# A change to a kernel

A Trainium2 kernel in raw Bass. Each change is traced through the code before it is run; then its result is given, and at the end why.

## The inputs

From the reference program:

~~~python
kernel_name = 'mk_adj_preln_d4_adj_r2_6878c0'
~~~

The reference program's inputs, by name, type and shape:

~~~text
x: float32 [128, 128, 128]
adj: float32 [128, 128, 128]
nodemask: float32 [128, 128]
L0_gnn_weight: float32 [256, 128]
L0_gnn_bias: float32 [128]
L1_gnn_weight: float32 [5, 128, 128]
L1_gnn_w_ih: float32 [384, 128]
L1_gnn_w_hh: float32 [384, 128]
L1_gnn_b_ih: float32 [384]
L1_gnn_b_hh: float32 [384]
L2_gnn_gamma: float32 [128]
L2_gnn_beta: float32 [128]
L2_gnn_W_self: float32 [128, 128]
L2_gnn_W_neigh: float32 [128, 128]
L3_gnn_eps: float32 [1]
L3_gnn_W1: float32 [128, 256]
L3_gnn_b1: float32 [256]
L3_gnn_W2: float32 [256, 128]
L3_gnn_b2: float32 [128]
~~~

## The kernel

This version passes the check below. Parts that the changes do not touch are left out, as marked.

~~~python
from contextlib import ExitStack
import concourse.bass as bass
from concourse import mybir
from concourse.alu_op_type import AluOpType as ALU
F32 = mybir.dt.float32
F16 = mybir.dt.float16
I32 = mybir.dt.int32
ACT = mybir.ActivationFunctionType
AX = mybir.AxisListType.X
P = 128
GRAPHS = 128
GB = 4
RING = 4
NG = GRAPHS // GB
W = GB * P
# ... lines 16 to 26 left out
NQ = NG // SLOTS
def after(eng, sem, value):
    if not (isinstance(value, int) and value <= 0):
        eng.wait_ge(sem, value)
def staggered(eng, stages):
    head = max(lag for lag, _ in stages) + RING
    head += -head % RING
    def plain(t):
        for lag, stage in stages:
            if 0 <= t - lag < NG:
                stage((t - lag) // RING, (t - lag) % RING)
    for t in range(head):
        plain(t)
    with eng.Fori(0, (NG - head) // RING) as i:
        for u in range(RING):
            for lag, stage in stages:
                k = head + u - lag
                stage(i + k // RING, k % RING)
    for t in range(NG, NG + head - RING):
        plain(t)
def dma_count(q, b, back):
    return (b - back) % RING, 16 * (q + (b - back) // RING + 1)
def cols(tile, g, j=None):
    return tile[:, bass.ds(g * W, W)] if j is None else tile[:, bass.ds(g * W + j * P, P)]
def graphs(ap):
    return ap.rearrange("p (b d) -> p b d", b=GB)
def prepare(nc, c):
    with ExitStack() as ctx:
        sb = lambda name, shape, dt=F32: ctx.enter_context(nc.sbuf_tensor(name, shape, dt))
# ... lines 56 to 65 left out
        fold = [ctx.enter_context(nc.psum_tensor(f"fold{l}", [P, W], F32)) for l in range(LAYERS)]
# ... lines 67 to 71 left out
        def _(sp):
            for dst, src in ((msgT[:], c["msgT_in"].rearrange("l k c -> k l c")), (ihT[:], c["ihT_in"]),
                             (wide[:, LAYERS, :], c["hhT_in"]), (bih[:], c["bih_in"]), (bhh[:], c["bhh_in"]),
                             (c["mask"][:], c["mask_in"])):
                sp.dma_start(dst, src).then_inc(loaded, 16)
        @block.gpsimd
        def _(pool):
            nc.gpsimd.memset(c["ident"][:], 0.0).then_inc(ident0, 1)
            pool.wait_ge(ident0, 1)
            nc.gpsimd.affine_select(out=c["ident"][:], in_=c["ident"][:], compare_op=ALU.not_equal, fill=1.0,
                                    base=0, pattern=[[-1, P]], channel_multiplier=1).then_inc(ident_ok, 1)
            pool.wait_ge(extremes, 2)
            nc.gpsimd.partition_all_reduce(ext_all[:], ext[:], P,
                                           bass.bass_isa.ReduceOp.absmax).then_inc(spread, 1)
# ... lines 86 to 92 left out
        def _(dve):
            count = [0]
            def linked(ins):
                count[0] += 1
                ins.then_inc(link, 1)
                dve.wait_ge(link, count[0])
            nc.vector.memset(c["minus_half"][:], -0.5)
            nc.vector.memset(c["ones"][:], 1.0)
# ... lines 101 to 115 left out
            nc.vector.tensor_scalar(c["gscale"][:], top[:, 0:1], 1.0 / (SW * SH), None, ALU.mult)
            nc.vector.tensor_scalar(c["bhn"][:], bhh[:, 2:3], wscale[:], SH, ALU.mult, ALU.mult)
            nc.vector.tensor_tensor(c["brz"][:], bih[:, 0:2], bhh[:, 0:2], ALU.add)
            nc.vector.tensor_copy(c["bin"][:], bih[:, 2:3])
            hi, lo = (c[n][:].rearrange("p l e -> p (l e)") for n in ("w_hi", "w_lo"))
            linked(nc.vector.tensor_scalar(hi, flat, wscale[:], None, ALU.mult))
            nc.vector.scalar_tensor_tensor(lo, flat, wscale[:], hi, ALU.mult, ALU.subtract).then_inc(done, 1)
            dve.wait_ge(done, 1)
def statistics(nc, dve, x_of, stats, stats_done, mv, moments_done, var, var_ready, nth):
    def raw():
        for j in range(GB):
            last = nc.vector.bn_stats(stats[:, j, :], x_of(j))
        last.then_inc(stats_done, 1)
    def moments():
        dve.wait_ge(stats_done, nth)
        nc.vector.nop(nofuse=True)
        for j in range(GB):
            last = nc.vector.bn_aggr(mv[:, j, :], stats[:, j, :])
        last.then_inc(moments_done, 1)
    def variance():
        dve.wait_ge(moments_done, nth)
        nc.vector.tensor_scalar(var, mv[:, :, 1], LN_EPS, None, ALU.add).then_inc(var_ready, 1)
    return raw, moments, variance
def per_node(ap):
    return ap.to_broadcast([P, GB, P])
def layer0(nc, c):
    x, adjT, pattern, sums = c["x"], c["adjT"], c["pattern"], c["sums"]
    with ExitStack() as ctx:
        sb = lambda name, shape, dt=F32: ctx.enter_context(nc.sbuf_tensor(name, shape, dt))
        sem = lambda name: ctx.enter_context(nc.semaphore(name))
        ring = lambda name, n, shape, dt=F32: [sb(f"l0_{name}{b}", shape, dt) for b in range(n)]
        ps = lambda name, shape: ctx.enter_context(nc.psum_tensor(name, shape, F32))
# ... lines 148 to 157 stand in the diff
        var = ring("var", 2, [P, GB])
        rstd = ring("rstd", RING, [P, GB])
# ... lines 160 to 178 stand in the diff
            sp.dma_start(bias[:], c["l0_b_in"].rearrange("p (b d) -> p b d", b=GB)).then_inc(w_loaded, 16)
            def load(q, b):
                g = RING * q + b
                after(sp, stats_done, g - 3)
# ... lines 183 to 189 stand in the diff
                  .then_inc(adj_loaded[b], 16)
            def keep(q, b):
                g = RING * q + b
# ... lines 193 to 199 stand in the diff
        def _(pool):
            def centre(q, b):
                g = RING * q + b
# ... lines 203 to 216 stand in the diff
                g = RING * q + b
                return statistics(nc, dve, lambda j: cols(x, g, j), stats[b % 2], stats_done, mv[b % 2],
                                  moments_done, var[b % 2][:], var_ready, g + 1)
            def raw(q, b):
                g = RING * q + b
                dve.wait_ge(x_loaded[b], dma_count(q, b, 0)[1])
                after(dve, centred, g - 1)
                of(q, b)[0]()
            def binary(q, b):
                g = RING * q + b
# ... lines 227 to 233 stand in the diff
                  .then_inc(row_done, 1)
            def inverse(q, b):
                dve.wait_ge(row_done, RING * q + b + 1)
# ... lines 237 to 247 stand in the diff
            def close(q, b):
                g = RING * q + b
# ... lines 250 to 257 stand in the diff
            def scale(q, b):
                g = RING * q + b
# ... lines 260 to 266 stand in the diff
                g = RING * q + b
                act.wait_ge(rows_turned, g + 1)
                after(act, first_done, g - 1)
                nc.scalar.activation(hT[b % 2][:], psH[:], ACT.Relu).then_inc(hT_done, 1)
                act.wait_ge(adj_turned, g + 1)
                after(act, second_done, g - 1)
                before, count = dma_count(q, b, 2)
                after(act, kept[before], count)
                nc.scalar.activation(aT[b % 2][:], psA[:], ACT.Copy).then_inc(aT_done, 1)
            def products(q, b):
# ... lines 277 to 290 stand in the diff
                g = RING * q + b
                pe.wait_ge(adj_loaded[b], dma_count(q, b, 0)[1])
                after(pe, aT_done, g)
                for j in range(GB):
                    last = nc.tensor.transpose(psA[:, j, :], adj[b][:, j, :], c["ident"][:])
                last.then_inc(adj_turned, 1)
# ... lines 297 to 304 stand in the diff
                after(pe, own_done, g - 1)
                for j in range(GB):
# ... lines 307 to 329 stand in the diff
    with ExitStack() as ctx:
        sb = lambda name, shape, dt=F32: ctx.enter_context(nc.sbuf_tensor(name, shape, dt))
        sem = lambda name: ctx.enter_context(nc.semaphore(name))
        ps = lambda name: ctx.enter_context(nc.psum_tensor(name, [P, W], F32))
        state = [sb(f"state{j}", [P, W]) for j in range(SLOTS)]
        state_hi = [sb(f"state_hi{j}", [P, W], F16) for j in range(SLOTS)]
        state_lo = [sb(f"state_lo{j}", [P, W], F16) for j in range(SLOTS)]
        node_hi = [sb(f"node_hi{b}", [P, W], F16) for b in range(2)]
        node_lo = [sb(f"node_lo{b}", [P, W], F16) for b in range(2)]
        agg_hi = [sb(f"agg_hi{b}", [P, W], F16) for b in range(2)]
        agg_lo = [sb(f"agg_lo{b}", [P, W], F16) for b in range(2)]
        cand = [sb(f"cand{b}", [P, W]) for b in range(2)]
        zgate = [sb(f"zgate{b}", [P, W]) for b in range(2)]
        diff = sb("diff", [P, W])
        rows = sb("rows", [P, W])
        stats = sb("l1_stats", [P, GB, 6])
        mv = sb("l1_mv", [P, GB, 2])
        var = sb("l1_var", [P, GB])
        rstd = sb("l1_rstd", [P, GB])
        psT = [ps(f"psT{b}") for b in range(2)]
        psQ = [ps(f"psQ{b}") for b in range(2)]
        psR, psZ, psI, psH = ps("psR"), ps("psZ"), ps("psI"), ps("psHn")
        (r_ready, z_ready, i_ready, h_ready, r_done, z_done, reset_done, pre_done, n_done, diff_done,
         gated, state_new) = (sem(n) for n in (
             "r_ready z_ready i_ready h_ready r_done z_done reset_done pre_done n_done diff_done "
             "gated state_new").split())
        (turned, node_hi_done, node_ready, agg_ready, agg_hi_done, agg_split, state_hi_done,
         state_ready) = (sem(n) for n in (
             "turned node_hi_done node_ready agg_ready agg_hi_done agg_split state_hi_done state_ready").split())
        (stats_done, moments_done, var_ready, rstd_ready, centred, rows_ready, out_turned, out_done) = (
            sem("l1_" + n) for n in (
                "stats_done moments_done var_ready rstd_ready centred rows_ready out_turned out_done").split())
        no_sum_done, sums_safe, roots_done = sem("no_sum_done"), sem("sums_safe"), sem("roots_done")
        block = ctx.enter_context(nc.Block())
        def place(q, k):
# ... lines 365 to 367 left out
            busy = not isinstance(group, int) or 0 <= group < NG
            return busy, since % QUAD < SLOTS, group, since % QUAD // SLOTS
        def steps_before(q, k):
            if isinstance(q, int):
# ... lines 372 to 381 left out
        def enters(q, k, by):
            busy, new, group, _ = place(q, k + by)
            return busy and new, group
        @block.tensor
        def _(pe):
            def gate(bank, gate_at, layer, hi, lo, start, stop):
                w_at = bass.ts(gate_at, P)
# ... lines 389 to 391 left out
            def turn(bank, src):
                for j in range(GB):
                    last = nc.tensor.transpose(bank[:, bass.ts(j, P)], src[:, bass.ts(j, P)], c["ident"][:])
                return last
            def transposes(q, k):
                busy, new, group, _ = place(q, k)
                b = k % 2
                if new:
                    left = group - SLOTS
                    if not (isinstance(left, int) and left < 0):
# ... lines 402 to 404 left out
                        turn(psT[b], state[k % SLOTS]).then_inc(out_turned, 1)
                    if busy:
                        pe.wait_ge(rows_ready, group + 1)
                        after(pe, node_ready, steps_before(q, k))
                        turn(psT[1 - b], rows).then_inc(turned, 1)
                elif busy:
# ... lines 411 to 414 left out
                    if past == 1 or isinstance(q, int):
                        pe.wait_ge(state_hi_done, steps_before(q, k - past + 1))
                    if past == 2 or isinstance(q, int):
                        after(pe, out_done, started - SLOTS + 1)
                    turn(psT[b], state[k % SLOTS]).then_inc(turned, 1)
            def aggregate(q, k):
                busy, _, group, _ = place(q, k)
                if not busy:
# ... lines 423 to 426 left out
                for j in range(GB):
                    at = bass.ts(j, P)
                    nc.tensor.matmul(psQ[b][:, at], node_hi[b][:, at], cols(pattern, group, j),
                                     start=True, stop=False)
                    last = nc.tensor.matmul(psQ[b][:, at], node_lo[b][:, at], cols(pattern, group, j),
                                            start=False, stop=True)
                last.then_inc(agg_ready, 1)
            def step(q, k):
                busy, _, _, layer = place(q, k)
                slot, b = k % SLOTS, k % 2
                before, this = steps_before(q, k), steps_before(q, k + 1)
                hi, lo = state_hi[slot][:], state_lo[slot][:]
                if busy:
                    pe.wait_ge(state_ready, this)
# ... lines 441 to 443 left out
                    gate(psH, N_, LAYERS, hi, lo, True, True).then_inc(h_ready, 1)
# ... lines 445 to 447 left out
                if busy:
                    pe.wait_ge(agg_split, this)
                    gate(psR, R_, layer, agg_hi[b][:], agg_lo[b][:], False, True).then_inc(r_ready, 1)
                    after(pe, pre_done, before)
                    gate(psI, N_, layer, agg_hi[b][:], agg_lo[b][:], True, True).then_inc(i_ready, 1)
                aggregate(q, k + 1)
                if busy:
# ... lines 455 to 459 left out
        def _(act):
            def node_high(q, k):
                busy, new, group, _ = place(q, k)
                if not busy:
# ... lines 464 to 467 left out
                else:
                    act.wait_ge(turned, steps_before(q, k + 1))
                after(act, agg_ready, steps_before(q, k - 1))
                nc.scalar.activation(node_hi[b][:], rows[:] if new else psT[b][:], ACT.Copy, scale=SH)\
                  .then_inc(node_hi_done, 1)
            def first_state(q, k):
                if enters(q, k, 0)[0]:
                    slot, b = k % SLOTS, k % 2
                    act.wait_ge(turned, steps_before(q, k + 1))
                    nc.scalar.activation(state[slot][:], psT[1 - b][:], ACT.Copy)
                    nc.scalar.activation(state_hi[slot][:], psT[1 - b][:], ACT.Copy, scale=SH)\
                      .then_inc(state_hi_done, 1)
            def aggregate_hi(q, k):
                if place(q, k)[0]:
                    b = k % 2
                    act.wait_ge(agg_ready, steps_before(q, k + 1))
                    after(act, z_ready, steps_before(q, k - 1))
                    nc.scalar.activation(agg_hi[b][:], psQ[b][:], ACT.Copy).then_inc(agg_hi_done, 1)
            def step(q, k):
                busy = place(q, k)[0]
                b = k % 2
                before, this = steps_before(q, k), steps_before(q, k + 1)
                node_high(q, k + 2)
                if busy:
                    act.wait_ge(r_ready, this)
                    after(act, state_new, steps_before(q, k - 1))
                    nc.scalar.activation(cand[b][:], psR[:], ACT.Sigmoid, bias=c["brz"][:, 0:1],
                                         scale=c["gscale"][:]).then_inc(r_done, 1)
                aggregate_hi(q, k + 1)
                if busy:
                    act.wait_ge(z_ready, this)
# ... lines 499 to 508 stand in the diff
                    act.wait_ge(state_new, before)
# ... lines 510 to 515 stand in the diff
            aggregate_hi(0, 0)
            quads(act, step)
        @block.gpsimd
        def _(pool):
            def root(group):
                pool.wait_ge(var_ready, group + 1)
                after(pool, rows_ready, group)
                nc.gpsimd.tensor_tensor(rstd[:], var[:], c["minus_half"][:], ALU.pow).then_inc(rstd_ready, 1)
            def centre(q, k, group):
                last_start = steps_before(q, k - STAGGER + 1)
                after(pool, turned, last_start)
                after(pool, node_ready, last_start)
                nc.gpsimd.tensor_tensor(graphs(rows[:]), graphs(cols(x, group)), per_node(mv[:, :, 0:1]),
                                        ALU.subtract).then_inc(centred, 1)
            def root_of_sums(q, part):
                at = sums[:, bass.ds(q * 2 * GB * SLOTS + part * GB, GB)]
                nc.gpsimd.tensor_tensor(at, at, c["minus_half"][:], ALU.pow).then_inc(roots_done, 1)
            def step(q, k):
                busy = place(q, k)[0]
                slot, b = k % SLOTS, k % 2
                before, this = steps_before(q, k), steps_before(q, k + 1)
                if busy:
                    pool.wait_ge(n_done, this)
                    after(pool, state_new, before)
                    nc.gpsimd.tensor_tensor(diff[:], state[slot][:], cand[b][:], ALU.subtract)\
                      .then_inc(diff_done, 1)
                    pool.wait_ge(diff_done, this)
                    pool.wait_ge(z_done, this)
                    nc.gpsimd.tensor_tensor(diff[:], diff[:], zgate[b][:], ALU.mult).then_inc(gated, 1)
                if enters(q, k, ROOT_AHEAD)[0]:
                    root(enters(q, k, ROOT_AHEAD)[1])
                if enters(q, k, CENTRE_AHEAD)[0]:
                    centre(q, k + CENTRE_AHEAD, enters(q, k, CENTRE_AHEAD)[1])
                if k % STAGGER in (1, 2) and k < QUAD:
                    root_of_sums(q, 2 * (k // STAGGER) + k % STAGGER - 1)
            for j in range(2):
                root(j)
                centre(0, STAGGER * j, j)
# ... lines 554 to 557 left out
        def _(dve):
            def of(group):
                return statistics(nc, dve, lambda j: cols(x, group, j), stats, stats_done, mv,
                                  moments_done, var[:], var_ready, group + 1)
            def raw(group):
                after(dve, moments_done, group)
                of(group)[0]()
            def moments(group):
                after(dve, centred, group)
                raw_, moments_, variance_ = of(group)
# ... lines 568 to 570 left out
            def make_rows(group):
                dve.wait_ge(centred, group + 1)
                dve.wait_ge(rstd_ready, group + 1)
                for j in range(GB):
                    last = nc.vector.tensor_scalar(rows[:, bass.ts(j, P)], rows[:, bass.ts(j, P)],
                                                   rstd[:, j:j + 1], 0.0, ALU.mult, ALU.max)
                last.then_inc(rows_ready, 1)
            def node_low(q, k):
                busy, new, _, _ = place(q, k)
                if busy:
# ... lines 581 to 585 left out
                slot = k % SLOTS
                dve.wait_ge(state_hi_done, steps_before(q, k + 1))
                nc.vector.scalar_tensor_tensor(state_lo[slot][:], state[slot][:], SH, state_hi[slot][:],
                                               ALU.mult, ALU.subtract).then_inc(state_ready, 1)
            def aggregate_low(q, k):
                if place(q, k)[0]:
                    b = k % 2
                    dve.wait_ge(agg_hi_done, steps_before(q, k + 1))
                    nc.vector.tensor_tensor(agg_lo[b][:], psQ[b][:], agg_hi[b][:], ALU.subtract)\
                       .then_inc(agg_split, 1)
            def leave(group, b):
                dve.wait_ge(out_turned, group + 1)
                for j in range(GB):
                    last = nc.vector.scalar_tensor_tensor(
                        cols(x, group, j), psT[b][:, bass.ts(j, P)],
                        c["mask"][:, bass.ds(group * GB + j, 1)], cols(x, group, j), ALU.mult, ALU.add)
                last.then_inc(out_done, 1)
            def update(q, k):
                if place(q, k)[0]:
                    dve.wait_ge(gated, steps_before(q, k + 1))
                    nc.vector.tensor_tensor(state[k % SLOTS][:], cand[k % 2][:], diff[:], ALU.add)\
                      .then_inc(state_new, 1)
            def step(q, k):
                busy = place(q, k)[0]
                b = k % 2
                this = steps_before(q, k + 1)
                node_low(q, k + 2)
                if busy:
                    dve.wait_ge(r_done, this)
                    dve.wait_ge(h_ready, this)
# ... lines 616 to 626 stand in the diff
                busy3, new3, _, _ = place(q, k + 3)
                if busy3 and not new3:
                    state_low(q, k + 3)
                if new2 and not (isinstance(group2, int) and group2 < SLOTS):
                    leave(group2 - SLOTS, b)
                for by, prepare_group in ((RAW_AHEAD, raw), (MOMENTS_AHEAD, moments), (ROWS_AHEAD, make_rows)):
                    if enters(q, k, by)[0]:
                        prepare_group(enters(q, k, by)[1])
            nc.vector.tensor_scalar(no_sum[:], sums[:], 0.0, None, ALU.is_equal).then_inc(no_sum_done, 1)
            raw(0)
            moments(0)
            dve.wait_ge(no_sum_done, 1)
            nc.vector.tensor_tensor(sums[:], sums[:], no_sum[:], ALU.add).then_inc(sums_safe, 1)
            make_rows(0)
            raw(1)
            moments(1)
            node_low(0, 0)
            state_low(0, 0)
            aggregate_low(0, 0)
            quads(dve, step)
            dve.wait_ge(out_done, NG)
def layer2(nc, c):
    x, adjT, sums = c["x"], c["adjT"], c["sums"]
    with ExitStack() as ctx:
        sb = lambda name, shape, dt=F32: ctx.enter_context(nc.sbuf_tensor(name, shape, dt))
        sem = lambda name: ctx.enter_context(nc.semaphore(name))
        ring = lambda name, n, shape, dt=F32: [sb(f"l2_{name}{b}", shape, dt) for b in range(n)]
        ps = lambda name, shape: ctx.enter_context(nc.psum_tensor(name, shape, F32))
        wcat = sb("l2_wcat", [P, 2, P])
        gb = sb("l2_gb", [P, 2])
        has_sum = sb("l2_has_sum", [P, NG * 2 * GB])
        rows = ring("rows", RING, [P, GB, P])
        xn = ring("xn", 2, [P, GB, P])
        aS = ring("aS", 2, [P, GB, P])
        xnT = ring("xnT", 2, [P, GB, P])
        u = ring("u", 2, [P, GB, P])
        own = ring("own", RING, [P, GB, P])
        pre = ring("pre", RING, [P, GB, P])
        soft = ring("soft", RING, [P, GB, P])
        stats = ring("stats", 2, [P, GB, 6])
        mv = ring("mv", 2, [P, GB, 2])
        var = ring("var", 2, [P, GB])
        rstd = ring("rstd", RING, [P, GB])
        stats2 = ring("stats2", 2, [P, GB, 6])
        mv2 = ring("mv2", RING, [P, GB, 2])
        var2 = ring("var2", 2, [P, GB])
        rstd2 = ring("rstd2", RING, [P, GB])
        psX = [ps(f"l2_psX{b}", [P, GB, P]) for b in range(2)]
        ps1 = [ps(f"l2_ps1{b}", [P, GB, 2 * P]) for b in range(2)]
        ps2 = [ps(f"l2_ps2{b}", [P, GB, P]) for b in range(2)]
        (w_loaded, w_link, w_ready, stats_done, moments_done, var_ready, rstd_ready, centred, rows_ready,
         stats2_done, moments2_done, var2_ready, rstd2_ready, xn_ready, aS_ready, xn_turned, xnT_done,
         first_done, u_done, own_done, second_done, pre_done, abs_done, exp_done, log_done, soft_done,
         x_done) = (
            sem("l2_" + n) for n in (
                "w_loaded w_link w_ready stats_done moments_done var_ready rstd_ready centred rows_ready "
                "stats2_done moments2_done var2_ready rstd2_ready xn_ready aS_ready xn_turned xnT_done "
                "first_done u_done own_done second_done pre_done abs_done exp_done log_done soft_done "
                "x_done").split())
        block = ctx.enter_context(nc.Block())
        @block.sync
        def _(sp):
            sp.dma_start(wcat[:, 0, :], c["l2_ws_in"]).then_inc(w_loaded, 16)
            sp.dma_start(wcat[:, 1, :], c["l2_wn_in"]).then_inc(w_loaded, 16)
            sp.dma_start(gb[:], c["l2_gb_in"]).then_inc(w_loaded, 16)
        @block.gpsimd
        def _(pool):
            def centre(q, b):
# ... lines 695 to 699 left out
                nc.gpsimd.tensor_tensor(rows[b][:], graphs(cols(x, g)), per_node(mv[b % 2][:, :, 0:1]),
# ... lines 701 to 706 left out
            def scale_adj(q, b):
                g = RING * q + b
                after(pool, second_done, g - 1)
                inner = sums[:, bass.ds(g * 2 * GB, GB)].rearrange("p (j o) -> p j o", o=1)
                nc.gpsimd.tensor_tensor(aS[b % 2][:], graphs(cols(adjT, g)), per_node(inner), ALU.mult)\
                  .then_inc(aS_ready, 1)
            def add(q, b):
                g = RING * q + b
                pool.wait_ge(soft_done, g + 1)
                nc.gpsimd.tensor_tensor(graphs(cols(x, g)), graphs(cols(x, g)), soft[b][:], ALU.add)\
                  .then_inc(x_done, 1)
            pool.wait_ge(w_ready, 1)
            staggered(pool, [(8, add), (3, scale_adj), (0, centre), (1, root2)])
            pool.wait_ge(x_done, NG)
        @block.vector
        def _(dve):
            def of_x(q, b):
                g = RING * q + b
                return statistics(nc, dve, lambda j: cols(x, g, j), stats[b % 2], stats_done, mv[b % 2],
# ... lines 726 to 729 left out
            def raw(q, b):
# ... lines 731 to 745 left out
            def outer(q, b):
                g = RING * q + b
                dve.wait_ge(second_done, g + 1)
                dve.wait_ge(own_done, g + 1)
                for j in range(GB):
                    last = nc.vector.scalar_tensor_tensor(pre[b][:, j, :], ps2[b % 2][:, j, :],
                                                          sums[:, bass.ds(g * 2 * GB + GB + j, 1)],
                                                          own[b][:, j, :], ALU.mult, ALU.add)
                last.then_inc(pre_done, 1)
            def finish(q, b):
# ... lines 756 to 758 left out
                nc.vector.scalar_tensor_tensor(flat(soft[b]), flat(pre[b]), 0.0, flat(soft[b]),
# ... lines 760 to 764 left out
            nc.vector.tensor_tensor(sums[:], sums[:], has_sum[:], ALU.mult).then_inc(w_link, 1)
            dve.wait_ge(w_link, 2)
            outer_part = sums[:].rearrange("p (g t j) -> p g t j", t=2, j=GB)[:, :, 1, :]
            nc.vector.tensor_scalar(outer_part, outer_part, -1.0, None, ALU.mult).then_inc(w_ready, 1)
            dve.wait_ge(w_ready, 1)
            staggered(dve, [(7, finish), (0, raw), (2, norm), (0, lambda q, b: of_x(q, b)[1]()), (5, outer),
# ... lines 771 to 773 left out
        def _(act):
            def scale(q, b):
# ... lines 776 to 778 left out
                for j in range(GB):
                    last = nc.scalar.activation(rows[b][:, j, :], rows[b][:, j, :], ACT.Relu,
                                                scale=rstd[b][:, j:j + 1])
                last.then_inc(rows_ready, 1)
            def turned(q, b):
                g = RING * q + b
                act.wait_ge(xn_turned, g + 1)
                after(act, first_done, g - 1)
                nc.scalar.activation(xnT[b % 2][:], psX[b % 2][:], ACT.Identity, bias=gb[:, 1:2],
                                     scale=gb[:, 0:1]).then_inc(xnT_done, 1)
            def products(q, b):
                g = RING * q + b
                act.wait_ge(first_done, g + 1)
                after(act, second_done, g - 1)
                nc.scalar.activation(u[b % 2][:], ps1[b % 2][:, :, P:2 * P], ACT.Copy).then_inc(u_done, 1)
                after(act, pre_done, g - 3)
                nc.scalar.activation(own[b][:], ps1[b % 2][:, :, 0:P], ACT.Copy).then_inc(own_done, 1)
            def magnitude(q, b):
                g = RING * q + b
                act.wait_ge(pre_done, g + 1)
                after(act, x_done, g - 3)
                nc.scalar.activation(soft[b][:], pre[b][:], ACT.Abs).then_inc(abs_done, 1)
            def exponential(q, b):
                act.wait_ge(abs_done, RING * q + b + 1)
                nc.scalar.activation(soft[b][:], soft[b][:], ACT.Exp, scale=-1.0).then_inc(exp_done, 1)
            def logarithm(q, b):
                act.wait_ge(exp_done, RING * q + b + 1)
                nc.scalar.activation(soft[b][:], soft[b][:], ACT.Ln, bias=1.0).then_inc(log_done, 1)
            nc.scalar.preload_act_table_set("natural_log_exp_and_others")
            act.wait_ge(w_loaded, 48)
            staggered(act, [(6, magnitude), (1, scale), (6, exponential), (3, products), (6, logarithm),
                            (2, turned)])
        @block.tensor
        def _(pe):
            def turn(q, b):
# ... lines 814 to 816 left out
                for j in range(GB):
                    last = nc.tensor.transpose(psX[b % 2][:, j, :], xn[b % 2][:, j, :], c["ident"][:])
                last.then_inc(xn_turned, 1)
            def first(q, b):
                g = RING * q + b
                pe.wait_ge(xnT_done, g + 1)
                after(pe, own_done, g - 1)
                for j in range(GB):
                    last = nc.tensor.matmul(ps1[b % 2][:, j, :], xnT[b % 2][:, j, :],
                                            wcat[:].rearrange("k t o -> k (t o)"), start=True, stop=True)
                last.then_inc(first_done, 1)
            def second(q, b):
                g = RING * q + b
                pe.wait_ge(u_done, g + 1)
                pe.wait_ge(aS_ready, g + 1)
                after(pe, pre_done, g - 1)
                for j in range(GB):
                    last = nc.tensor.matmul(ps2[b % 2][:, j, :], aS[b % 2][:, j, :], u[b % 2][:, j, :],
                                            start=True, stop=True)
                last.then_inc(second_done, 1)
            pe.wait_ge(w_ready, 1)
            staggered(pe, [(4, second), (3, first), (2, turn)])
def layer3(nc, c):
    x, adjT = c["x"], c["adjT"]
    HID = 2
    with ExitStack() as ctx:
        sb = lambda name, shape, dt=F32: ctx.enter_context(nc.sbuf_tensor(name, shape, dt))
        sem = lambda name: ctx.enter_context(nc.semaphore(name))
        ring = lambda name, n, shape, dt=F32: [sb(f"l3_{name}{b}", shape, dt) for b in range(n)]
        ps = lambda name, shape: ctx.enter_context(nc.psum_tensor(name, shape, F32))
# ... lines 847 to 852 left out
        rows = ring("rows", RING, [P, GB, P])
        aI = ring("aI", RING, [P, GB, P])
        gT = ring("gT", 2, [P, W])
        hid = ring("hid", 2, [P, HID, W])
        out = ring("out", RING, [P, GB, P])
        stats = ring("stats", 2, [P, GB, 6])
        mv = ring("mv", RING, [P, GB, 2])
        var = ring("var", 2, [P, GB])
        rstd = ring("rstd", RING, [P, GB])
        psG = [ps(f"l3_psG{b}", [P, W]) for b in range(2)]
        psA = [ps(f"l3_psA{b}", [P, HID, W]) for b in range(2)]
        psO = [ps(f"l3_psO{b}", [P, GB, P]) for b in range(2)]
        stored = [sem(f"l3_stored{b}") for b in range(RING)]
        (w_loaded, eps_ready, loop_ready, stats_done, moments_done, var_ready, rstd_ready, normed, rows_ready,
         aI_ready, mixed, gT_done, hidden, hid_done, projected, summed, out_ready) = (
            sem("l3_" + n) for n in (
                "w_loaded eps_ready loop_ready stats_done moments_done var_ready rstd_ready normed rows_ready "
                "aI_ready mixed gT_done hidden hid_done projected summed out_ready").split())
        block = ctx.enter_context(nc.Block())
        @block.sync
        def _(sp):
            for dst, src in ((w1[:], c["l3_w1_in"].rearrange("k (t o) -> k t o", t=HID)),
# ... lines 875 to 877 left out
                sp.dma_start(dst, src).then_inc(w_loaded, 16)
            def store(q, b):
                g = RING * q + b
                sp.wait_ge(out_ready, g + 1)
                sp.dma_start(c["out"][bass.ts(g, GB)].rearrange("b n d -> n b d"), out[b][:])\
                  .then_inc(stored[b], 16)
            staggered(sp, [(0, store)])
            for b in range(RING):
                sp.wait_ge(stored[b], 16 * NG // RING)
        @block.gpsimd
        def _(pool):
# ... lines 889 to 893 left out
            def loops(q, b):
                g = RING * q + b
                after(pool, mixed, g - 3)
                nc.gpsimd.tensor_tensor(aI[b][:], graphs(cols(adjT, g)), self_loop[:], ALU.add)\
                  .then_inc(aI_ready, 1)
            def bias(q, b):
# ... lines 900 to 903 left out
            staggered(pool, [(7, bias), (0, root), (1, loops)])
        @block.vector
        def _(dve):
            def of_x(q, b):
                g = RING * q + b
                return statistics(nc, dve, lambda j: cols(x, g, j), stats[b % 2], stats_done, mv[b],
                                  moments_done, var[b % 2][:], var_ready, g + 1)
            def raw(q, b):
                after(dve, rstd_ready, RING * q + b - 1)
                of_x(q, b)[0]()
            def norm(q, b):
# ... lines 915 to 917 left out
                for j in range(GB):
                    last = nc.vector.tensor_scalar(rows[b][:, j, :], cols(x, g, j), mv[b][:, j, 0:1],
# ... lines 920 to 924 left out
            def finish(q, b):
                g = RING * q + b
                dve.wait_ge(projected, g + 1)
                before, count = dma_count(q, b, RING)
                after(dve, stored[before], count)
                nc.vector.tensor_tensor(out[b][:], psO[b % 2][:], graphs(cols(x, g)), ALU.add)\
# ... lines 931 to 934 left out
            for j in range(GB):
                nc.vector.tensor_scalar(self_loop[:, j, :], c["ident"][:], eps1[:], None, ALU.mult)\
                  .then_inc(loop_ready, 1)
            staggered(dve, [(0, raw), (1, norm), (0, lambda q, b: of_x(q, b)[1]()), (1, clip), (6, finish),
                            (0, lambda q, b: of_x(q, b)[2]())])
        @block.scalar
        def _(act):
            def mixed_rows(q, b):
# ... lines 943 to 945 left out
                nc.scalar.activation(gT[b % 2][:], psG[b % 2][:], ACT.Copy).then_inc(gT_done, 1)
            def hidden_rows(q, b):
# ... lines 948 to 950 left out
                for t in range(HID):
                    last = nc.scalar.activation(hid[b % 2][:, t, :], psA[b % 2][:, t, :], ACT.Relu,
                                                bias=b1[:, t:t + 1])
                last.then_inc(hid_done, 1)
            act.wait_ge(w_loaded, 5 * 16)
            staggered(act, [(3, hidden_rows), (2, mixed_rows)])
        @block.tensor
        def _(pe):
            def mix(q, b):
# ... lines 960 to 963 left out
                for j in range(GB):
                    last = nc.tensor.matmul(psG[b % 2][:, bass.ts(j, P)], rows[b][:, j, :], aI[b][:, j, :],
# ... lines 966 to 974 left out
            def project(q, b):
# ... lines 976 to 978 left out
                for j in range(GB):
                    for t in range(HID):
                        last = nc.tensor.matmul(psO[b % 2][:, j, :], hid[b % 2][:, t, bass.ts(j, P)], w2[:, t, :],
# ... lines 982 to 984 left out
            staggered(pe, [(5, project), (3, hide), (2, mix)])
def gnn_stack_kernel(nc, c):
    with ExitStack() as ctx:
        sb = lambda name, shape, dt=F32: ctx.enter_context(nc.sbuf_tensor(name, shape, dt))
        c["x"] = sb("x", [P, NG * W])
        c["adjT"] = sb("adjT", [P, NG * W])
        c["sums"] = sb("sums", [P, NG * 2 * GB])
        c["no_sum"] = sb("no_sum", [P, NG * 2 * GB], mybir.dt.uint8)
        c["w_hi"] = sb("w_hi", [P, LAYERS + 1, GATES * P], F16)
        c["w_lo"] = sb("w_lo", [P, LAYERS + 1, GATES * P], F16)
        c["ident"] = sb("ident", [P, P])
        c["ones"] = sb("ones", [P, 1])
        c["minus_half"] = sb("minus_half", [P, GB])
        c["mask"] = sb("mask", [P, GRAPHS])
        c["gscale"] = sb("gscale", [P, 1])
        c["bhn"] = sb("bhn", [P, 1])
        c["brz"] = sb("brz", [P, 2])
        c["bin"] = sb("bin", [P, 1])
        with nc.sbuf_tensor("pattern", [P, NG * W], F16) as c["pattern"]:
# ... lines 1004 to 1008 left out
def kernel(**inputs):
# ... lines 1010 to 1014 left out
    spread = lambda v: np.ascontiguousarray(np.broadcast_to(np.tile(v, GB), (P, W)))
    arrays = {
        "x_in": a["x"], "adj_in": a["adj"],
# ... lines 1018 to 1035 left out
~~~

## The check

Each version is built for the chip and then run in the instruction-level simulator with its race detector on. The run must end, and the outputs must be finite and agree with the reference within bounds. A version can fail by a data race, a semaphore race, a deadlock, NaN or inf, wrong values, a read of memory that it has not written, or a refusal by the build. The simulator fills memory that was never written with NaN and refuses most reads of bytes that still belong to an earlier tile.

## Change 1, to the kernel above

~~~diff
--- before.py
+++ after.py
@@ -148,10 +148,10 @@
         wcat = sb("l0_wcat", [P, 2, P])
         bias = sb("l0_bias", [P, GB, P])
         adj = ring("adj", RING, [P, GB, P])
-        hn = ring("hn", 2, [P, GB, P])
+        hn = ring("hn", RING, [P, GB, P])
         hT = ring("hT", 2, [P, GB, P])
         aT = ring("aT", 2, [P, GB, P])
-        u = ring("u", 2, [P, GB, P])
+        u = ring("u", 2, [P, GB, P + 1])
         pre = ring("pre", 2, [P, GB, P])
         stats = ring("stats", 2, [P, GB, 6])
         mv = ring("mv", 2, [P, GB, 2])
@@ -160,19 +160,24 @@
         rinv = ring("rinv", 2, [P, GB])
         psA, psH = ps("l0_psA", [P, GB, P]), ps("l0_psH", [P, GB, P])
         ps1 = [ps(f"l0_ps1{b}", [P, GB, 2 * P]) for b in range(2)]
-        ps2, psS = ps("l0_ps2", [P, GB, P]), ps("l0_psS", [P, W])
+        ps2 = ps("l0_ps2", [P, 2, W])
+        of_graph = lambda j: ps2[:, j // 2, bass.ds(j % 2 * (P + 1), P + 1)]
+        row_part = ps2[:, :, 0:2 * (P + 1)].rearrange("p t (j d) -> p t j d", j=2)[:, :, :, P]
+        column_part = ps2[:, 1, W - GB:W]
         w_loaded = sem("l0_w_loaded")
         x_loaded = [sem(f"x_loaded{b}") for b in range(RING)]
         adj_loaded = [sem(f"adj_loaded{b}") for b in range(RING)]
         kept = [sem(f"kept{b}") for b in range(RING)]
         (stats_done, moments_done, var_ready, rstd_ready, centred, rows_ready, pattern_done, rows_turned,
-         adj_turned, hT_done, aT_done, first_done, sums_ready, u_done, own_done, sums_done, biased, row_done,
-         rinv_done, second_done, gathered, x_done) = (
+         adj_turned, hT_done, aT_done, first_done, columns_ready, u_done, own_done, columns_done, sums_done,
+         ones_set, biased, row_done, rinv_done, second_done, gathered, x_done) = (
             sem("l0_" + n) for n in (
                 "stats_done moments_done var_ready rstd_ready centred rows_ready pattern_done rows_turned "
-                "adj_turned hT_done aT_done first_done sums_ready u_done own_done sums_done biased row_done "
-                "rinv_done second_done gathered x_done").split())
+                "adj_turned hT_done aT_done first_done columns_ready u_done own_done columns_done "
+                "sums_done ones_set biased row_done rinv_done second_done gathered x_done").split())
         block = ctx.enter_context(nc.Block())
+        def at_most_all(count):
+            return min(count, NG) if isinstance(count, int) else count
         @block.sync
         def _(sp):
             sp.dma_start(wcat[:], c["l0_w_in"].rearrange("(t k) o -> k t o", t=2)).then_inc(w_loaded, 16)
@@ -183,7 +188,7 @@
                 nc.sync.nop(nofuse=True)
                 sp.dma_start(graphs(cols(x, g)), c["x_in"][bass.ts(g, GB)].rearrange("b n d -> n b d"))\
                   .then_inc(x_loaded[b], 16)
-                after(sp, sums_ready, g - 3)
+                after(sp, adj_turned, g - 3)
                 after(sp, pattern_done, g - 3)
                 nc.sync.nop(nofuse=True)
                 sp.dma_start(adj[b][:], c["adj_in"][bass.ts(g, GB)].rearrange("b n d -> n b d"))\
@@ -193,7 +198,7 @@
                 sp.wait_ge(aT_done, g + 1)
                 nc.sync.nop(nofuse=True)
                 sp.dma_start(graphs(cols(adjT, g)), aT[b % 2][:]).then_inc(kept[b], 16)
-            staggered(sp, [(3, keep), (0, load)])
+            staggered(sp, [(4, keep), (0, load)])
             for b in range(RING):
                 sp.wait_ge(kept[b], 16 * NG // RING)
         @block.gpsimd
@@ -203,14 +208,14 @@
                 pool.wait_ge(var_ready, g + 1)
                 nc.gpsimd.tensor_tensor(rstd[b][:], var[b % 2][:], c["minus_half"][:], ALU.pow)\
                   .then_inc(rstd_ready, 1)
-                after(pool, rows_turned, g - 1)
-                nc.gpsimd.tensor_tensor(hn[b % 2][:], graphs(cols(x, g)), per_node(mv[b % 2][:, :, 0:1]),
+                after(pool, rows_turned, g - 3)
+                nc.gpsimd.tensor_tensor(hn[b][:], graphs(cols(x, g)), per_node(mv[b % 2][:, :, 0:1]),
                                         ALU.subtract).then_inc(centred, 1)
             def add_bias(q, b):
                 g = RING * q + b
                 pool.wait_ge(own_done, g + 1)
                 nc.gpsimd.tensor_tensor(pre[b % 2][:], pre[b % 2][:], bias[:], ALU.add).then_inc(biased, 1)
-            staggered(pool, [(4, add_bias), (1, centre)])
+            staggered(pool, [(5, add_bias), (1, centre)])
         @block.vector
         def _(dve):
             def of(q, b):
@@ -227,7 +232,18 @@
                 dve.wait_ge(adj_loaded[b], dma_count(q, b, 0)[1])
                 nc.vector.tensor_scalar(graphs(cols(pattern, g)), adj[b][:], 0.0, None, ALU.not_equal)\
                   .then_inc(pattern_done, 1)
+            def column_sums(q, b):
+                g = RING * q + b
+                dve.wait_ge(columns_ready, g + 1)
+                nc.vector.tensor_copy(sums[:, bass.ds(g * 2 * GB + GB, GB)], column_part)\
+                  .then_inc(columns_done, 1)
             def row_sums(q, b):
+                g = RING * q + b
+                dve.wait_ge(second_done, g + 1)
+                dve.wait_ge(columns_ready, at_most_all(g + 3))
+                nc.vector.tensor_copy(sums[:, bass.ds(g * 2 * GB, GB)].rearrange("p (t j) -> p t j", t=2),
+                                      row_part).then_inc(sums_done, 1)
+            def safe_sums(q, b):
                 g = RING * q + b
                 dve.wait_ge(sums_done, g + 1)
                 nc.vector.tensor_scalar(rinv[b % 2][:], sums[:, bass.ds(g * 2 * GB, GB)], ROW_EPS, None, ALU.add)\
@@ -237,11 +253,10 @@
                 nc.vector.reciprocal(rinv[b % 2][:], rinv[b % 2][:]).then_inc(rinv_done, 1)
             def gather(q, b):
                 g = RING * q + b
-                dve.wait_ge(second_done, g + 1)
                 dve.wait_ge(biased, g + 1)
                 dve.wait_ge(rinv_done, g + 1)
                 for j in range(GB):
-                    last = nc.vector.scalar_tensor_tensor(pre[b % 2][:, j, :], ps2[:, j, :],
+                    last = nc.vector.scalar_tensor_tensor(pre[b % 2][:, j, :], of_graph(j)[:, 0:P],
                                                           rinv[b % 2][:, j:j + 1], pre[b % 2][:, j, :],
                                                           ALU.mult, ALU.add)
                 last.then_inc(gathered, 1)
@@ -250,8 +265,11 @@
                 dve.wait_ge(gathered, g + 1)
                 nc.vector.scalar_tensor_tensor(cols(x, g), pre[b % 2][:].rearrange("p b d -> p (b d)"), 0.0,
                                                cols(x, g), ALU.max, ALU.add).then_inc(x_done, 1)
-            staggered(dve, [(4, row_sums), (1, raw), (4, inverse), (1, lambda q, b: of(q, b)[1]()), (1, binary),
-                            (1, lambda q, b: of(q, b)[2]()), (4, gather), (4, close)])
+            for b in range(2):
+                nc.vector.memset(u[b][:, :, P:P + 1], 1.0).then_inc(ones_set, 1)
+            staggered(dve, [(5, row_sums), (1, raw), (5, safe_sums), (1, lambda q, b: of(q, b)[1]()),
+                            (5, inverse), (3, column_sums), (1, lambda q, b: of(q, b)[2]()), (5, gather),
+                            (1, binary), (5, close)])
             dve.wait_ge(x_done, NG)
         @block.scalar
         def _(act):
@@ -260,7 +278,7 @@
                 act.wait_ge(centred, g + 1)
                 act.wait_ge(rstd_ready, g + 1)
                 for j in range(GB):
-                    last = nc.scalar.activation(hn[b % 2][:, j, :], hn[b % 2][:, j, :], ACT.Copy,
+                    last = nc.scalar.activation(hn[b][:, j, :], hn[b][:, j, :], ACT.Copy,
                                                 scale=rstd[b][:, j:j + 1])
                 last.then_inc(rows_ready, 1)
             def turned(q, b):
@@ -277,14 +295,11 @@
                 g = RING * q + b
                 act.wait_ge(first_done, g + 1)
                 after(act, second_done, g - 1)
-                nc.scalar.activation(u[b % 2][:], ps1[b % 2][:, :, P:2 * P], ACT.Copy).then_inc(u_done, 1)
+                nc.scalar.activation(u[b % 2][:, :, 0:P], ps1[b % 2][:, :, P:2 * P], ACT.Copy).then_inc(u_done, 1)
                 after(act, x_done, g - 1)
                 nc.scalar.activation(pre[b % 2][:], ps1[b % 2][:, :, 0:P], ACT.Copy).then_inc(own_done, 1)
-                act.wait_ge(sums_ready, g + 1)
-                nc.scalar.activation(sums[:, bass.ds(g * 2 * GB, 2 * GB)], psS[:, 0:2 * GB], ACT.Copy)\
-                  .then_inc(sums_done, 1)
-            staggered(act, [(2, scale), (3, products), (2, turned)])
-            act.wait_ge(sums_done, NG)
+            staggered(act, [(2, scale), (3, turned), (4, products)])
+            act.wait_ge(own_done, NG)
         @block.tensor
         def _(pe):
             def turn(q, b):
@@ -297,8 +312,17 @@
                 pe.wait_ge(rows_ready, g + 1)
                 after(pe, hT_done, g)
                 for j in range(GB):
-                    last = nc.tensor.transpose(psH[:, j, :], hn[b % 2][:, j, :], c["ident"][:])
+                    last = nc.tensor.transpose(psH[:, j, :], hn[b][:, j, :], c["ident"][:])
                 last.then_inc(rows_turned, 1)
+            def columns(q, b):
+                g = RING * q + b
+                pe.wait_ge(adj_loaded[b], dma_count(q, b, 0)[1])
+                after(pe, columns_done, g)
+                after(pe, gathered, g - 2)
+                for j in range(GB):
+                    last = nc.tensor.matmul(column_part[:, j:j + 1], adj[b][:, j, :], c["ones"][:],
+                                            start=True, stop=True)
+                last.then_inc(columns_ready, 1)
             def first(q, b):
                 g = RING * q + b
                 pe.wait_ge(hT_done, g + 1)
@@ -307,23 +331,19 @@
                     last = nc.tensor.matmul(ps1[b % 2][:, j, :], hT[b % 2][:, j, :],
                                             wcat[:].rearrange("k t o -> k (t o)"), start=True, stop=True)
                 last.then_inc(first_done, 1)
+            def second(q, b):
+                g = RING * q + b
+                pe.wait_ge(u_done, g + 1)
                 pe.wait_ge(aT_done, g + 1)
-                after(pe, sums_done, g)
-                for t, side in enumerate((aT[b % 2], adj[b])):
-                    for j in range(GB):
-                        last = nc.tensor.matmul(psS[:, t * GB + j:t * GB + j + 1], side[:, j, :], c["ones"][:],
-                                                start=True, stop=True)
-                last.then_inc(sums_ready, 1)
-            def second(q, b):
-                g = RING * q + b
-                pe.wait_ge(u_done, g + 1)
                 after(pe, gathered, g)
-                for j in range(GB):
-                    last = nc.tensor.matmul(ps2[:, j, :], aT[b % 2][:, j, :], u[b % 2][:, j, :],
+                pe.wait_ge(columns_done, at_most_all(g + 2))
+                for j in range(GB):
+                    last = nc.tensor.matmul(of_graph(j), aT[b % 2][:, j, :], u[b % 2][:, j, :],
                                             start=True, stop=True)
                 last.then_inc(second_done, 1)
             pe.wait_ge(w_loaded, 32)
-            staggered(pe, [(4, second), (3, first), (2, turn)])
+            pe.wait_ge(ones_set, 2)
+            staggered(pe, [(5, second), (3, columns), (3, turn), (4, first)])
 def layer1(nc, c):
     x, pattern, w_hi, w_lo, sums, no_sum = (c[n] for n in "x pattern w_hi w_lo sums no_sum".split())
     R_, Z_, N_ = range(GATES)
@@ -499,10 +519,6 @@
                     after(act, gated, steps_before(q, k - 1))
                     nc.scalar.activation(zgate[b][:], psZ[:], ACT.Sigmoid, bias=c["brz"][:, 1:2],
                                          scale=c["gscale"][:]).then_inc(z_done, 1)
-                if busy:
-                    act.wait_ge(pre_done, this)
-                    nc.scalar.activation(cand[b][:], cand[b][:], ACT.Tanh, bias=c["bin"][:],
-                                         scale=c["gscale"][:]).then_inc(n_done, 1)
                 first_state(q, k + 2)
                 busy3, new3, _, _ = place(q, k + 3)
                 if busy3 and not new3:
@@ -510,6 +526,10 @@
                     slot = (k - 1) % SLOTS
                     nc.scalar.activation(state_hi[slot][:], state[slot][:], ACT.Copy, scale=SH)\
                       .then_inc(state_hi_done, 1)
+                if busy:
+                    act.wait_ge(pre_done, this)
+                    nc.scalar.activation(cand[b][:], cand[b][:], ACT.Tanh, bias=c["bin"][:],
+                                         scale=c["gscale"][:]).then_inc(n_done, 1)
             nc.scalar.preload_act_table_set("sigmoid_and_others")
             node_high(0, 0)
             first_state(0, 0)
@@ -616,11 +636,11 @@
                     nc.vector.scalar_tensor_tensor(cand[b][:], psH[:], c["bhn"][:], cand[b][:], ALU.add, ALU.mult)\
                       .then_inc(reset_done, 1)
                 aggregate_low(q, k + 1)
+                update(q, k - 1)
                 if busy:
                     dve.wait_ge(reset_done, this)
                     dve.wait_ge(i_ready, this)
                     nc.vector.tensor_tensor(cand[b][:], cand[b][:], psI[:], ALU.add).then_inc(pre_done, 1)
-                update(q, k - 1)
                 _, new2, group2, _ = place(q, k + 2)
                 if enters(q, k, 2)[0]:
                     state_low(q, k + 2)
~~~

### Trace

1. Hunks, in order.
- H1: `hn` ring grows from 2 to 4; `u` becomes [P,4,129].
- H2: `psS` goes; `ps2` becomes [P,2,512]; views `of_graph`, `row_part`, `column_part`; `sums_ready` goes; `columns_ready`, `columns_done`, `ones_set` arrive; `at_most_all`.
- H3: the `adj[b]` load waits on `adj_turned` g-3 in place of `sums_ready` g-3.
- H4: SP `keep` lag 3 to 4.
- H5: Pool `centre` writes `hn[b]`, waits `rows_turned` g-3; `add_bias` lag 5.
- H6: DVE gains `column_sums` and a new `row_sums`; the old one becomes `safe_sums`.
- H7: `gather` drops `second_done` and reads `of_graph(j)`.
- H8: ones memset into `u`; new DVE lags.
- H9, H10: ACT uses `hn[b]`, writes `u[..., 0:P]`, loses the `sums` copy; new lags.
- H11, H12: PE gains `columns`, loses the `psS` matmuls; `second` writes `of_graph(j)`; new lags.
- H13 to H15: layer1 Tanh moves later on ACT; `update(q, k - 1)` moves earlier on DVE.

2. PSUM. Banks: `psA` 1, `psH` 1, `ps1` 2 x 2, `ps2` 2, total 8. `of_graph(j)` covers columns 0-128 or 129-257 of bank j//2, inside one bank, 129 <= 512. `row_part` reads columns 128 and 257 of both banks, in order t, j = graphs 0-3. `column_part` is columns 508-511 of bank 1, disjoint. Every matmul has `start=True, stop=True`; the Trainium skill, page "PSUM — Partial Sum Buffer", states that such a matmul clears bits and not data, so neighbours survive. Both DVE copies take one PSUM input.

3. Values. `u[:, j, 128]` is set by the memset, `ones_set` reaches 2, PE waits for it. ACT writes only columns 0-127, disjoint bytes. aT.T @ ones gives the old t=0 sum; `columns` gives the old t=1 sum into `sums[g*8+4 : g*8+8]`. The arithmetic is unchanged.

4. `staggered`. NG = 32. Max lag 5 gives head 9 + 3 = 12, Fori 5 trips, tail t = 32..39, which reaches group 31 at t = 36. SP lag 4: head 8, 6 trips, tail to 35, keep(31) at t = 35. ACT lag 4 likewise. Groups inside the PE loop for `second` run 7..26, so g+3 <= 29; groups 27..31 are ints and are clamped to 32.

5. Bank 1 exclusion. The same page warns that disjoint columns of one bank still collide across engines.
- columns(g) against column_sums(g-1): `after(pe, columns_done, g)`.
- columns(g) against row_sums and gather(g-3): `after(pe, gathered, g - 2)`; gather(g-3) follows rinv_done, row_done, sums_done of that group.
- row_sums(g) waits `columns_ready` g+3, i.e. columns(g+2) complete. columns(g+3) waits `gathered` g+1.
- second(g) waits `columns_done` g+2 and `gathered` g.
- column_sums(g+2) against second(g): on DVE row_sums(g) precedes it at t = g+5 and has waited `second_done` g+1.
- gather(g) inherits `second_done` through `rinv_done`, which covers the dropped wait.
Each pair is ordered.

6. Deadlock? PE at t: second(t-5), columns(t-3), turn(t-3), first(t-4). DVE at t: row_sums(t-5) needs second(t-5) and columns(t-3), both PE at t. second(t-5) needs column_sums(t-4) and gather(t-6), both DVE at t-1, and `u_done` from ACT products at t-1, which needs first(t-5), PE at t-1. columns(t-3) needs column_sums(t-4) and gather(t-6), at t-1. ACT turned(t-3) needs second(t-5) (PE at t, first in order) and keep(t-5), SP at t-1. turn(t-3) needs scale(t-3), ACT at t-1. products(t-4) needs close(t-6), DVE at t-1. load(t) needs turn(t-4), PE at t-1, and binary(t-4). Pool add_bias(t-5) needs products at t-1; centre(t-1) needs variance(t-1), DVE at t, which stands behind row_sums(t-5) and needs no Pool work of t. gather(t-5) needs add_bias(t-5), first in Pool's tick. No cycle appears.

7. `hn`. centre(g) waits `rows_turned` g-3: turn(g-4) has read `hn[b]`. `rstd[b]`, written before that wait: its reader scale(g-4) must be done. centre(g-1) waited `rows_turned` g-4, which only covers scale(g-5). The other wait is `var_ready` g+1, DVE at t = g+1, after row_sums(g-4), which waited `second_done` g-3; second(g-4) follows turn(g-4), which waited `rows_ready` g-3. Ordered.

8. `aT`, `u`, `pre`, `rinv`. turned(g) waits `second_done` g-1 and `kept`; `second` waits `aT_done` g+1. `first` keeps the `hT_done` wait. safe_sums(g) writes `rinv[b % 2]`, last read by gather(g-2); it waits `sums_done` g+1, reached via second(g), which waited `gathered` g. Closed by that chain.

9. `adj[b]`. Readers of group g: binary (DVE), turn (PE), and now columns (PE matmul, `adj[b][:, j, :]` as stationary operand). load(g+4) waits `adj_turned` g+1 and `pattern_done` g+1, with no wait on `columns_ready`. Does `adj_turned` cover columns(g)? The PE list is `[(5, second), (3, columns), (3, turn), (4, first)]`: at t = g+3 columns(g) is issued before turn(g). Example g = 0: t = 3, four column matmuls, then four transposes, the last increments `adj_turned` to 1, and load(4) may then overwrite `adj[0]`. The Trainium skill, page "TensorE: Matmul & The Clock Gate", states that matmuls start and end in program order and that a transpose is a matmul; the only reorder pulls weight loads earlier. The increment therefore fires after columns(0) has finished reading. Same for g = 27, load(31). How the detector credits this order is not printed.

10. `sums` for later layers. The removed `act.wait_ge(sums_done, NG)` is replaced by DVE writes: row_sums(31) is consumed through to `x_done`; column_sums(31) is covered through second(31), which waits `columns_done` 32, then gather and close, and `dve.wait_ge(x_done, NG)`.

11. Layer1, ACT. Tanh(k) now follows `first_state(k+2)` and the `state_hi` copy, which waits `state_new` before = update(k-1). On DVE update(k-1) now precedes `pre_done`(k); it needs `gated`(k-1), hence Tanh(k-1), ACT step k-1. No cycle. `first_state(k+2)` needs `turned` from PE; the transposes' position and some waits stand in omitted lines. The printed waits (`rows_ready`, `node_ready`, `state_hi_done`, `out_done`) do not show a dependence on Tanh(k): Pool centre for that group runs steps ahead, with constants that are not printed.

12. Layer1, data. update(k-1) touches `state`, `cand[1-b]`, `diff`; its new neighbours touch `agg_lo`, `cand[b]` and PSUM, so no shared bytes. Pool's `diff` write waits `state_new` before. Sigmoid into `cand[b]` at step k waits update(k-2). `leave` and `state_low` still follow update(k-1). Tanh(k) writes `cand[b]` after `pre_done` this; Pool reads after `n_done`. Does any later write lean on Tanh(k) preceding `first_state(k+2)`? That writes the entering slot after `turned`, which follows the leaving turn of that slot on PE; Tanh(k) concerns another slot.

13. Weighing. PSUM space fits exactly, bank sharing is ordered in every pair, values are unchanged, and no cycle shows. The riskiest access is the `adj[b]` reload against `columns`, closed by `after(sp, adj_turned, g - 3)` with columns issued ahead of turn on PE. The residual risks are that ordering and the omitted layer1 lines. The forecast is a pass.

Verdict before the run: it passes the check (chance of passing: 66 in 100).

### Result

The version passed the check.

## Why change 1 passed

A near version failed with a data race:

~~~text
PsumBankConflict: PSUM bank conflict (core 0): PE WRITE(l0_ps2) and the earlier DVE READ(l0_ps2) both use PSUM bank 7, partitions 0-31, and nothing orders them: the earlier instruction is DVE instruction #64 and engine PE is only synchronized with DVE instructions through #53.
Prior Instruction I-579 : DVE TensorCopy wait:S[l0_columns_ready]>=2 out=[dt.float32@sums_set+12:[[256, 128], [1, 4]]] in=[dt.float32@l0_ps2_set+1020:[[1024, 128], [1, 4]]]  update:S[l0_columns_done]++1
[cut]
~~~

From that version to this one (the hunks that bear on the fault; 4 others are left out):

~~~diff
--- before.py
+++ after.py
@@ -177,4 +177,6 @@
                 "sums_done ones_set biased row_done rinv_done second_done gathered x_done").split())
         block = ctx.enter_context(nc.Block())
+        def at_most_all(count):
+            return min(count, NG) if isinstance(count, int) else count
         @block.sync
         def _(sp):
@@ -266,6 +269,6 @@
                 nc.vector.memset(u[b][:, :, P:P + 1], 1.0).then_inc(ones_set, 1)
             staggered(dve, [(5, row_sums), (1, raw), (5, safe_sums), (1, lambda q, b: of(q, b)[1]()),
-                            (5, inverse), (1, binary), (1, lambda q, b: of(q, b)[2]()), (5, gather),
-                            (3, column_sums), (5, close)])
+                            (5, inverse), (3, column_sums), (1, lambda q, b: of(q, b)[2]()), (5, gather),
+                            (1, binary), (5, close)])
             dve.wait_ge(x_done, NG)
         @block.scalar
@@ -330,4 +337,5 @@
                 pe.wait_ge(aT_done, g + 1)
                 after(pe, gathered, g)
+                pe.wait_ge(columns_done, at_most_all(g + 2))
                 for j in range(GB):
                     last = nc.tensor.matmul(of_graph(j), aT[b % 2][:, j, :], u[b % 2][:, j, :],
~~~

The tightest place is the second bank of `ps2`. Graphs 2 and 3 (columns 0-257) and `column_part` (columns 508-511) share it, with PE writing and DVE reading. The Trainium skill, page "PSUM — Partial Sum Buffer", states that two engines on one bank and quadrant collide even at disjoint columns. The message applies the same rule.

The read in the message is `column_sums` for g = 1. It waits `columns_ready` >= 2, writes `sums` at 8 + 4 = 12, and reads `ps2` at 512 + 508 = 1020. The PE write is not named. It is likely `second` for g = 0, where `after(pe, gathered, g)` emits no wait and nothing else in the near version ordered PE behind that copy.

The line that closes this is `pe.wait_ge(columns_done, at_most_all(g + 2))`. For g = 0 it waits for 2, which is the increment of that very copy. `at_most_all` caps the count at 32 for g = 31, where 33 would never arrive.

For later groups the near version ran `column_sums` after `gather` in the DVE tick, so `gathered` did not cover it either. The passing list moves it ahead of `gather`. Each edit alone: not run. The simulator pass settles nothing about the chip.

The trace in hindsight. Step 5 decided it: it paired each PE write to the shared bank with each DVE read and quoted the `columns_done` g+2 wait that the near version lacked. Step 4 is loose, since the cap acts only on counts above 32, in "groups 27..31 are ints and are clamped to 32": `row_sums` waits 30, 31, 32, 32, 32 and `second` waits 29, 30, 31, 32, 32. Steps 11 and 12 rested on left-out lines (the order of the transposes, `SLOTS`, the ahead constants). The pass settles those for the simulator, and also the doubt in step 9, since the detector accepted `adj_turned` as covering `columns`. Step 13 ranked the `adj[b]` reload as riskiest, but the only failing run points to the shared bank.

To carry over. When a change packs a second result into spare columns of a PSUM bank, list every read and write of that bank, on PE, ACT and DVE alike, and find what orders each pair on different engines, in both directions. Include the first group, where an `after` with count 0 emits no wait.
